# A change to a kernel

A Trainium2 kernel in raw Bass. Each change is traced through the code before it is run; then its result is given, and at the end why.

## The inputs

The reference program's inputs, by name, type and shape:

~~~text
L0_attn_hidden_states: float32 [4, 512, 512]
L0_attn_attention_mask: int32 [2, 1024]
L0_attn_ln_g: float32 [512]
L0_attn_ln_b: float32 [512]
L0_attn_Wq: float32 [512, 512]
L0_attn_bq: float32 [512]
L0_attn_Wqa: float32 [512, 512]
L0_attn_bqa: float32 [512]
L0_attn_Wk: float32 [512, 512]
L0_attn_bk: float32 [512]
L0_attn_Wka: float32 [512, 512]
L0_attn_bka: float32 [512]
L0_attn_Wv: float32 [512, 512]
L0_attn_bv: float32 [512]
L0_ffn_gate_w: int32 [2048, 512]
L0_ffn_gate_scale: float32 [2048]
L0_ffn_up_w: int32 [2048, 512]
L0_ffn_up_scale: float32 [2048]
L0_ffn_down_w: int32 [512, 2048]
L0_ffn_down_scale: float32 [512]
L1_attn_Wq: float32 [512, 2048]
L1_attn_Wk: float32 [512, 2048]
L1_attn_Wv: float32 [512, 2048]
L1_attn_Wz: float32 [512, 2048]
L1_attn_Wa: float32 [512, 16]
L1_attn_Wb: float32 [512, 16]
L1_attn_conv_q_w: float32 [2048, 4]
L1_attn_conv_k_w: float32 [2048, 4]
L1_attn_conv_v_w: float32 [2048, 4]
L1_attn_norm_w: float32 [2048]
L1_attn_Wout: float32 [2048, 512]
L1_ffn_Wg: float32 [8, 512, 512]
L1_ffn_Wu: float32 [8, 512, 512]
L1_ffn_Wd: float32 [8, 512, 512]
L1_ffn_Wr: float32 [512, 8]
L1_ffn_temperature: float32 [1]
~~~

## The kernel

This version passes the check below. Parts that the changes do not touch are left out, as marked.

~~~python
import math
from contextlib import ExitStack, contextmanager
import numpy as np
import concourse.bass as bass
from concourse import mybir
F32 = mybir.dt.float32
F32R = mybir.dt.float32r
I32 = mybir.dt.int32
ALU = mybir.AluOpType
ACT = mybir.ActivationFunctionType
AX = mybir.AxisListType
P = 128
BATCH, SEQ, HID = 4, 512, 512
TOK = BATCH * SEQ
KC = HID // P
NTT = TOK // P
TPB = SEQ // P
HEADS, HDIM, LAGS = 16, 128, 4
# ... lines 19 to 25 left out
def f32(ap):
    return ap.bitcast(F32)
def product(pe, out, left, right, first=True, last=True):
    n = len(left)
    for k in range(n):
# ... lines 31 to 33 left out
        done = pe.matmul(out, ll, rh, start=False, stop=last and k == n - 1)
    return done
# ... lines 36 to 44 left out
def wait_apart(eng, sem, value):
    eng.wait_ge(sem, value)
    if not isinstance(value, int):
        eng.nop(nofuse=True)
class Chain:
    def __init__(self, eng, sem, base=0, apart=False):
        self.eng, self.sem, self.n, self.base, self.apart = eng, sem, 0, base, apart
    def link(self, ins):
        ins.then_inc(self.sem, 1)
# ... lines 54 to 59 left out
class Norm(Part):
    def __init__(self, nc, ctx, name, mem, rows=None, banks=None, normalise=True, rms=None, store=None):
        sem = Sems(nc, name)
        self.mem, self.normalise, self.turn, self.rms, self.store = mem, normalise, banks is not None, rms, store
        self.rows = rows
        self.turned = banks and [b.rearrange("p (k n) -> p k n", n=P) for b in banks]
        small = lambda what, shape: ctx.enter_context(nc.sbuf_tensor(f"{name}_{what}", shape, F32))
        self.stats, self.mv = small("stats", [P, TPB, 6]), small("mv", [P, TPB, 2])
        self.std, self.rstd = small("std", [P, TPB]), small("rstd", [P, TPB])
        if rms:
            self.ms = small("ms", [P, NTT])
            self.saved, self.res, self.ssum = rms
            self.s_ms = sem("ms")
            self.s_root = sem("root")
# ... lines 74 to 78 left out
        self.s_std = sem("std")
        self.s_row = sem("row")
        self.s_xn = sem("xn")
        self.s_turn = sem("turn")
        self.s_hi = sem("hi")
        self.s_lo = sem("lo")
        self.s_store = sem("store")
    def row(self, g, t):
        return self.mem["x_tok"][:, bass.ds((g * TPB + t) * HID, HID)]
    def load(self, sp, g):
        for t in range(TPB):
            sp.dma_start(self.res[t], self.saved[:, bass.ds((g * TPB + t) * HID, HID)]).then_inc(self.s_res, 16)
# ... lines 91 to 93 left out
    def sync(self, sp):
        if self.rms:
            with sp.Fori(1, BATCH) as g:
                wait_apart(sp, self.s_sum, g * TPB)
                self.load(sp, g)
        if self.store is not None:
            with sp.Fori(0, BATCH) as g:
                wait_apart(sp, self.s_row, g * TPB + TPB)
                sp.dma_start(self.store.rearrange("(j p) n -> p j n", p=P)[:, bass.ds(g * TPB, TPB), :],
                             self.mem["x_tok"][:, bass.ds(g * (TPB * HID), TPB * HID)]
                             .rearrange("p (j n) -> p j n", n=HID)).then_inc(self.s_store, 16)
            sp.wait_ge(self.s_store, 16 * BATCH)
    def statistics(self, dve, g):
        if self.rms:
            wait_apart(dve, self.s_res, (g + 1) * (16 * TPB))
            for t in range(TPB):
                dve.scalar_tensor_tensor(self.row(g, t), self.row(g, t), self.ms[:, bass.ds(g * TPB + t, 1)],
                                         self.res[t], op0=ALU.mult, op1=ALU.add).then_inc(self.s_sum, 1)
            wait_apart(dve, self.s_sum, g * TPB + TPB)
        for t in range(TPB):
            dve.bn_stats(self.stats[:, t, :], self.row(g, t)).then_inc(self.s_stat, 1)
        wait_apart(dve, self.s_stat, g * TPB + TPB)
        for t in range(TPB):
# ... lines 117 to 141 stand in the diff
            dve.wait_ge(self.s_ms, 1)
# ... lines 143 to 166 stand in the diff
                           ALU.pow).then_inc(self.s_std, 1)
    def gpsimd(self, pool):
        half = self.mem["minus_half"]
        if self.rms:
            pool.wait_ge(self.s_ms, 2)
            pool.tensor_tensor(self.ms[:, :], self.ms[:, :], half[:, 0:NTT], ALU.pow).then_inc(self.s_root, 1)
        if self.normalise:
            with pool.Fori(0, BATCH) as g:
                self.root(pool, g)
    def scalar(self, act):
        if self.turn:
            with act.Fori(0, BATCH) as g:
                for t in range(TPB):
# ... lines 180 to 185 stand in the diff
                for t in range(TPB):
                    pe.wait_ge(self.s_xn, g * TPB + (t + 1))
                    pe.wait_ge(self.s_lo, g * TPB + (t + 1))
                    for k in range(KC):
                        last = pe.transpose(self.turned[t][:, k, :], self.rows[t][:, k * P:(k + 1) * P],
                                            self.mem["ident"][:, :])
                    last.then_inc(self.s_turn, 1)
            pe.wait_ge(self.s_lo, NTT + TPB)
def gated_units(nc, name, mem, w_gate, w_up, w_down, units, before, name_after, scales=None, expert_weight=None,
                store=None):
    x_tok, xT_hi, xT_lo = mem["x_tok"], mem["xT_hi"], mem["xT_lo"]
    quantised = scales is not None
    with phase(nc) as ctx:
        sem = Sems(nc, name)
        def sb(what, shape, dt=F32):
            return ctx.enter_context(nc.sbuf_tensor(f"{name}_{what}", shape, dt))
        def bank(what):
            return ctx.enter_context(nc.psum_tensor(f"{name}_{what}", [P, 512], F32))
# ... lines 204 to 219 left out
        U = [bank(f"U{r}") for r in range(2)]
        D = [bank(f"D{r}") for r in range(TPB)]
# ... lines 222 to 233 left out
        s_acc = sem("acc")
        spare = [flat[1][m][:, k * HID:(k + 1) * HID] for m in range(3) for k in range(W // HID)]
        spare += [t[:, :] for t in (*gated, *inner)]
        s_ahead = sem("ahead")
        ahead = before(ctx, spare, [w_hi[1][0][:, k * HID:(k + 1) * HID] for k in range(2)],
                       [b[:, :] for b in (*D, *G, *U)])
        after = Norm(nc, ctx, name_after, mem, store=store)
        NB = 2
        CH = FPU * BATCH
# ... lines 243 to 247 left out
        def weight_split_hi(act, pair, u, p):
            for m in range(3):
                if quantised:
                    act.wait_ge(s_deq, u * 3 + (m + 1))
                elif m == 0:
                    act.wait_ge(s_raw[p], pair * 48 + 48)
                act.activation(w_hi[p][m][:, :], flat[p][m], ACT.Copy).then_inc(s_whi, 1)
        with nc.Block() as block:
            @block.sync
            def _(sp):
# ... lines 258 to 260 left out
                def load(u, p):
                    for m, w in enumerate((w_gate, w_up, w_down)):
                        src = w[u, :, :] if isinstance(u, int) else w[bass.ds(u, 1), :, :].rearrange("a p n -> (a p) n")
                        sp.dma_start(raw[p][m][:, :], src).then_inc(s_raw[p], 16)
                for part in ahead:
                    part.early(sp)
                load(0, 0)
                for part in ahead:
                    part.sync(sp)
# ... lines 270 to 275 left out
                after.sync(sp)
            @block.tensor
            def _(pe):
                for part in ahead:
                    part.tensor(pe)
                pe.sem_inc(s_ahead, 1)
                pe.sem_inc(s_d, 2 * TPB)
                def gate_up(u, t, p):
# ... lines 284 to 286 left out
                    for f in range(FPU):
                        r = u * CH + (t * FPU + f)
                        pe.wait_ge(s_h, r + 1)
                        cols = slice(t * SEQ, (t + 1) * SEQ)
                        for m, (out, done) in enumerate(((G, s_g), (U, s_u))):
                            left = [(w_hi[p][m][:, k * UNIT + f * P:k * UNIT + (f + 1) * P],
                                     w_lo[p][m][:, k * UNIT + f * P:k * UNIT + (f + 1) * P]) for k in range(KC)]
                            right = [(xT_hi[:, k, cols], xT_lo[:, k, cols]) for k in range(KC)]
                            product(pe, out[f][:, :], left, right).then_inc(done, 1)
                def down(u, t, p):
                    s = u * BATCH + t
                    pe.wait_ge(s_hlo, s * FPU + 2 + FPU)
                    for tt in range(TPB):
                        pe.wait_ge(s_acc, s * TPB + (tt + 1))
# ... lines 301 to 305 left out
                def body(i, last):
                    steps = [(2 * i + p, t, p) for p in range(2) for t in range(BATCH)]
                    for n, step in enumerate(steps):
                        if n + 1 < len(steps):
                            gate_up(*steps[n + 1])
                        elif not last:
                            gate_up(2 * i + 2, 0, 0)
                        down(*step)
                rotated(pe, lambda: gate_up(0, 0, 0), body)
            @block.scalar
# ... lines 316 to 325 stand in the diff
                        r = u * CH + (t * FPU + f)
                        act.wait_ge(s_g, r + 1)
                        wait_apart(act, s_h, r + 1)
                        if quantised:
                            sc = scale_gate[:, bass.ds(u * FPU + f, 1)]
                            act.activation(gated[f][:, :], G[f][:, :], ACT.Silu, scale=sc).then_inc(s_silu, 1)
# ... lines 332 to 334 left out
                        act.wait_ge(s_d, (u * BATCH + t) * TPB + TPB)
                        act.activation(in_hi[t % 2][:, f, :], inner[f][:, :], ACT.Copy).then_inc(s_hhi, 1)
                def body(i, last):
                    for p in range(2):
                        for t in range(BATCH):
                            step(2 * i + p, t, p)
                            if t == 1 and not (last and p):
                                act.wait_ge(s_d, (2 * i + p) * (BATCH * TPB) + 2 * TPB)
                                weight_split_hi(act, i + p, 2 * i + p + 1, 1 - p)
                rotated(act, lambda: None, body)
            @block.gpsimd
            def _(pool):
                pool.sem_inc(s_hlo, 2)
                def weight_split_lo(u, p):
                    for m in range(3):
                        pool.wait_ge(s_whi, u * 3 + (m + 1))
                        pool.tensor_tensor(w_lo[p][m][:, :], flat[p][m], f32(w_hi[p][m][:, :]),
                                           ALU.subtract).then_inc(s_wlo, 1)
                for part in ahead:
                    part.gpsimd(pool)
                weight_split_lo(0, 0)
                def body(i, last):
                    for p in range(2):
                        for t in range(BATCH):
                            for f in range(FPU):
                                r = (2 * i + p) * CH + (t * FPU + f)
                                pool.wait_ge(s_hhi, r + 1)
                                pool.tensor_tensor(in_lo[t % 2][:, f, :], inner[f][:, :],
# ... lines 363 to 370 stand in the diff
                dve.sem_inc(s_h, NB)
                dve.sem_inc(s_acc, TPB)
                def dequantise(pair, p):
                    dve.wait_ge(s_raw[p], pair * 48 + 48)
                    for m in range(2):
                        dve.tensor_scalar(flat[p][m], raw[p][m][:, :], 128.0, None,
                                          ALU.subtract).then_inc(s_deq, 1)
                    for f in range(FPU):
                        last = dve.scalar_tensor_tensor(flat[p][2][:, f * HID:(f + 1) * HID],
                                                        raw[p][2][:, f * HID:(f + 1) * HID], 128.0,
                                                        scale_down[:, :], op0=ALU.subtract, op1=ALU.mult)
                    last.then_inc(s_deq, 1)
                def inner_chunks(u, t, p):
                    for f in range(FPU):
# ... lines 385 to 388 left out
                        if quantised:
                            ins = dve.scalar_tensor_tensor(inner[f][:, :], U[f][:, :],
                                                           scale_up[:, bass.ds(u * FPU + f, 1)], gated[f][:, :],
                                                           op0=ALU.mult, op1=ALU.mult)
                        else:
                            ins = dve.tensor_tensor(inner[f][:, :], U[f][:, :], gated[f][:, :], ALU.mult)
                        ins.then_inc(s_h, 1)
                def add(u, t, p, e):
                    for tt in range(TPB):
                        s = (u * BATCH + t) * TPB + tt
                        dve.wait_ge(s_d, s + 2 * TPB + 1)
                        dve.wait_ge(s_acc, s + 1)
                        j = t * TPB + tt
                        row = x_tok[:, j * HID:(j + 1) * HID]
                        if expert_weight is None:
                            ins = dve.tensor_tensor(row, D[tt][:, :], row, ALU.add)
                        else:
                            ins = dve.scalar_tensor_tensor(row, D[tt][:, :],
                                                           expert_weight[:, bass.ds(e + j * EXPERTS, 1)], row,
                                                           op0=ALU.mult, op1=ALU.add)
                        ins.then_inc(s_acc, 1)
                if quantised:
                    dve.wait_ge(s_const, 48)
# ... lines 412 to 417 stand in the diff
                        if n + 1 < len(steps):
                            inner_chunks(*steps[n + 1])
                        elif not last:
# ... lines 421 to 430 stand in the diff
        eng.wait_ge(sem, value)
def pooled_attention(nc, mem, x, w, biases):
    x_tok, ident = mem["x_tok"], mem["ident"]
    NAMES = ("q", "qa", "k", "ka", "v")
    SCALE = 1.0 / math.sqrt(HID)
    with phase(nc) as ctx:
        sem = Sems(nc, "pool")
        def sb(what, shape, dt=F32):
            return ctx.enter_context(nc.sbuf_tensor(f"pool_{what}", shape, dt))
# ... lines 440 to 452 left out
        stats, mv = sb("stats", [P, TPB, 6]), sb("mv", [P, TPB, 2])
        var, rstd = sb("var", [P, TPB]), sb("rstd", [P, TPB])
# ... lines 455 to 457 left out
        turned = [ctx.enter_context(nc.psum_tensor(f"pool_turned{j}", [P, TPB, P], F32)) for j in range(2)]
# ... lines 459 to 489 left out
        def place(kind, b, m):
# ... lines 491 to 493 left out
            return n if isinstance(b, int) and b == 0 else FRONT + (b - 1) * SLOT + 2 * KC + n
        def in_slots(eng, prologue, slot):
            prologue()
            with eng.Fori(0, BATCH - 1) as i:
                slot(i, i + 1)
            slot(BATCH - 1, None)
        with nc.Block() as block:
            @block.sync
            def _(sp):
                view = x_tok[:, :].rearrange("p (j n) -> p j n", n=HID)
                def row(b):
                    sp.dma_start(view[:, b * TPB:(b + 1) * TPB, :],
                                 x[b, :, :].rearrange("(j p) n -> p j n", p=P)).then_inc(s_x, 16)
                    sp.wait_ge(s_x, (b + 1) * 16)
# ... lines 508 to 511 left out
                row(0)
                for n in ORDER[1:]:
                    weight(n)
                for b in range(1, BATCH):
                    row(b)
            @block.tensor
            def _(pe):
# ... lines 519 to 529 left out
                def turn(b):
                    pe.wait_ge(s_n1, b * N1 + N1)
                    for k in range(KC):
                        until(pe, s_hf, b * KC + (k - 1))
                        for t in range(TPB):
                            last = pe.transpose(turned[k % 2][:, t, :], xn[:, t, k * P:(k + 1) * P], ident[:, :])
# ... lines 536 to 572 left out
            def _(act):
# ... lines 574 to 578 left out
                def split_hi(n):
                    act.wait_ge(s_raw[n], 16)
                    act.activation(w_hi[n][:, :, :], staging[n][:, :, :], ACT.Copy).then_inc(s_whi, 1)
# ... lines 582 to 584 left out
                def turn(b, first=False):
                    for k in range(KC):
# ... lines 587 to 593 left out
                        act.activation(h_hi[:, k, :], hf[k % 2][:, :], ACT.Copy).then_inc(s_hhi, 1)
                def queries_and_keys(b, first=False):
                    for m in range(KC):
# ... lines 597 to 603 left out
                        act.activation(m_hi[:, m, :], qf[:, m, :], ACT.Copy).then_inc(s_qhi, 1)
# ... lines 605 to 609 left out
                def exponentials(kind, b, column, free_sem, free_value):
                    for m in range(KC):
                        src = bank(kind, b, m)
                        if free_sem is not None:
# ... lines 614 to 616 left out
                def split_mixed(b):
                    for m in range(KC):
                        act.wait_ge(s_p1, b * ROW + (m + 1) * 6)
                        act.wait_ge(s_mm, place("qa", b, KC - 1) + 1)
                        act.activation(m_hi[:, m, :], mixed[:, m, :], ACT.Copy).then_inc(s_mhi, 1)
# ... lines 622 to 642 left out
            def _(pool):
                def weight_lo(at):
                    n = ORDER[at]
                    pool.wait_ge(s_whi, at + 1)
                    pool.tensor_tensor(w_lo[n][:, :, :], staging[n][:, :, :], f32(w_hi[n][:, :, :]),
                                       ALU.subtract).then_inc(s_wlo_p, 1)
                def split_lo(hi_sem, lo_sem, hi, lo, src, b):
                    for m in range(KC):
                        pool.wait_ge(hi_sem, b * KC + (m + 1))
                        pool.tensor_tensor(lo[:, m, :], src(m), f32(hi[:, m, :]), ALU.subtract).then_inc(lo_sem, 1)
                def root(b, steps, n, src, out, done):
                    pool.wait_ge(steps, b * n + 3 * TPB)
                    pool.tensor_tensor(out[:, :], src[:, :], mem["minus_half"][:, 0:TPB], ALU.pow).then_inc(done, 1)
# ... lines 656 to 674 left out
            def _(dve):
                dve.sem_inc(s_p2, 1)
                dve.sem_inc(s_add, 2)
                def row(b, t):
                    return x_tok[:, (b * TPB + t) * HID:(b * TPB + t + 1) * HID] if isinstance(b, int) else \
                        x_tok[:, bass.ds(b * (TPB * HID) + t * HID, HID)]
                def weight_lo(at):
                    n = ORDER[at]
                    dve.wait_ge(s_whi, at + 1)
                    dve.tensor_tensor(w_lo[n][:, :, :], staging[n][:, :, :], f32(w_hi[n][:, :, :]),
                                      ALU.subtract).then_inc(s_wlo_d, 1)
                def first_norm(b, first=False):
                    wait_apart(dve, s_x, b * 16 + 16)
                    at = b * N1
                    for t in range(TPB):
                        dve.bn_stats(stats[:, t, :], row(b, t)).then_inc(s_n1, 1)
                    for t in range(TPB):
                        wait_apart(dve, s_n1, at + (t + 1))
                        dve.bn_aggr(mv[:, t, :], stats[:, t, :]).then_inc(s_n1, 1)
                    for t in range(TPB):
                        dve.wait_ge(s_n1, at + (TPB + t + 1))
                        dve.tensor_scalar(var[:, t:t + 1], mv[:, t, 1:2], LN_EPS, None, ALU.add).then_inc(s_n1, 1)
# ... lines 697 to 699 left out
                    for t in range(TPB):
                        dve.tensor_scalar(xn[:, t, :], row(b, t), mv[:, t, 0:1], rstd[:, t:t + 1],
                                          ALU.subtract, ALU.mult).then_inc(s_n1, 1)
                def pooling(kind, b, m, sem_, at, gain, by, out):
# ... lines 704 to 706 left out
                    chain.link(dve.tensor_tensor_scan(cum[:, :], ones[:, :].to_broadcast([P, SEQ]), e[:, :], 0.0, ALU.mult, ALU.add))
                    chain.link(dve.reciprocal(cum[:, :], cum[:, :]))
                    chain.link(dve.tensor_tensor(e[:, :], e[:, :], cum[:, :], ALU.mult))
                    chain.link(dve.tensor_tensor(e[:, :], e[:, :], gain, ALU.mult))
                    chain.link(dve.tensor_tensor_scan(cum[:, :], ones[:, :].to_broadcast([P, SEQ]), e[:, :], 0.0, ALU.mult, ALU.add))
                    chain.link(dve.tensor_tensor(out, cum[:, :], by, ALU.mult))
# ... lines 713 to 721 left out
                def second_norm(b):
                    at = b * N2
                    for t in range(TPB):
                        dve.wait_ge(s_b, b * TPB + (t + 1))
                        dve.tensor_tensor(row(b, t), row(b, t), back[t % 2][:, :], ALU.add).then_inc(s_add, 1)
                        wait_apart(dve, s_add, b * TPB + (t + 3))
                        dve.bn_stats(stats2[:, t, :], row(b, t)).then_inc(s_n2, 1)
# ... lines 729 to 735 left out
                    for t in range(TPB):
                        dve.tensor_scalar(row(b, t), row(b, t), mv2[:, t, 0:1], rstd2[:, t:t + 1],
                                          ALU.subtract, ALU.mult).then_inc(s_n2, 1)
# ... lines 739 to 746 left out
                def slot(b, nxt):
                    if nxt is not None:
# ... lines 749 to 751 left out
                    if nxt is not None:
                        first_pooling(nxt)
                in_slots(dve, prologue, slot)
class Projection(Part):
    def __init__(self, nc, ctx, name, mem, w, n, by_token, n_tok, parts, plain, banks, by_feature=None):
        sem = Sems(nc, name)
        self.mem, self.w, self.n, self.n_tok = mem, w, n, n_tok
        self.by_token, self.by_feature = by_token, by_feature
        (self.w_hi, self.w_lo), (self.w_f, self.rows) = parts, plain
        self.prod, self.turned = banks
        self.s_w, self.s_hi, self.s_lo = sem("w"), sem("hi"), sem("lo")
# ... lines 763 to 766 left out
        self.s_out = sem("out")
    def early(self, sp):
        sp.dma_start(self.w_f, self.w).then_inc(self.s_w, 16)
    def early_scalar(self, act):
        act.wait_ge(self.s_w, 16)
        act.activation(self.w_hi, self.w_f, ACT.Copy).then_inc(self.s_hi, 1)
    def gpsimd(self, pool):
        pool.wait_ge(self.s_hi, 1)
        pool.tensor_tensor(self.w_lo, self.w_f, f32(self.w_hi), ALU.subtract).then_inc(self.s_lo, 1)
    def sync(self, sp):
        if self.by_feature is not None:
            with sp.Fori(0, BATCH) as b:
                wait_apart(sp, self.s_r, b + 1)
                sp.dma_start(self.by_feature[:, bass.ds(b * SEQ, SEQ)], self.rows[0:self.n, :]).then_inc(self.s_out, 16)
            sp.wait_ge(self.s_out, 16 * BATCH)
    def vector(self, dve):
        n = self.n_tok
        with dve.Fori(0, BATCH) as b:
            wait_apart(dve, self.s_t, b + 1)
            dve.tensor_copy(self.by_token[:, bass.ds(b * (TPB * n), TPB * n)].rearrange("p (t n) -> p t n", n=n),
                            self.turned.rearrange("p (t n) -> p t n", n=P)[:, :, 0:n]).then_inc(self.s_c, 1)
        dve.wait_ge(self.s_c, BATCH)
    def scalar(self, act):
        for b in range(BATCH):
            act.wait_ge(self.s_p, b + 1)
            if b:
                act.wait_ge(self.s_t, b)
                if self.by_feature is not None:
                    act.wait_ge(self.s_out, 16 * b)
            act.activation(self.rows, self.prod, ACT.Copy).then_inc(self.s_r, 1)
    def tensor(self, pe):
        xT_hi, xT_lo = self.mem["xT_hi"], self.mem["xT_lo"]
        pe.wait_ge(self.s_lo, 1)
        for b in range(BATCH):
            cols = slice(b * SEQ, (b + 1) * SEQ)
            if b:
                pe.wait_ge(self.s_r, b)
            product(pe, self.prod, [(self.w_hi[:, k * P:(k + 1) * P], self.w_lo[:, k * P:(k + 1) * P]) for k in range(KC)],
                    [(xT_hi[:, k, cols], xT_lo[:, k, cols]) for k in range(KC)]).then_inc(self.s_p, 1)
# ... lines 806 to 808 left out
            for t in range(TPB):
                last = pe.transpose(self.turned[:, t * P:(t + 1) * P], self.rows[:, t * P:(t + 1) * P],
                                    self.mem["ident"][:, :])
            last.then_inc(self.s_t, 1)
        pe.wait_ge(self.s_c, BATCH)
def lagged_attention(nc, mem, w_heads, w_out, conv, norm_w, tables, band, lag_a, lag_b, saved, before):
    x_tok, xT_hi, xT_lo, ident = mem["x_tok"], mem["xT_hi"], mem["xT_lo"], mem["ident"]
    PAD = LAGS - 1
    BAND = P + PAD
    STEPS = HEADS * BATCH
    CONV = LAGS
    SPLIT_AT = {1: (0, 1), 2: (2, 3), 3: (4,)}
    with phase(nc) as ctx:
        sem = Sems(nc, "lag")
        def sb(what, shape, dt=F32):
            return ctx.enter_context(nc.sbuf_tensor(f"lag_{what}", shape, dt))
        def bank(what, shape=(P, SEQ)):
            return ctx.enter_context(nc.psum_tensor(f"lag_{what}", list(shape), F32))
# ... lines 827 to 850 left out
        ssum = mem["ssum"]
        A, B = bank("A"), bank("B")
        scores = bank("scores", (P, TPB, 256))
        NORM_AT = 160
        VT, O = bank("VT"), bank("O")
        OP = [bank(f"OP{j}") for j in range(2)]
        ahead = before(ctx, [t[:, :] for t in (*swapped, cq, ck, y, cv[0])], [wo_hi[1][:, :], wo_lo[1][:, :]],
# ... lines 858 to 865 stand in the diff
        s_sq, s_sk, s_sv, s_sz = sem("sq"), sem("sk"), sem("sv"), sem("sz")
        s_cqk = sem("cqk")
        s_cv = sem("cv")
        s_swap = [sem(f"swap_{n}") for n in "qk"]
        s_cos = sem("cos")
# ... lines 871 to 884 left out
        s_acc = sem("acc")
        def slots(eng, task):
            def slot(i, c):
                steps = []
                for lag in range(4):
                    ok = not isinstance(i, int) or 0 <= 8 * i + c - lag < STEPS
# ... lines 891 to 899 left out
        class Step:
            def __init__(self, i, c):
                if not isinstance(i, int):
                    self.s, self.head = i * 8 + c, i * 2 + c // BATCH
                else:
                    self.s, self.head = 8 * i + c, 2 * i + c // BATCH
                self.b, self.buf, self.wbuf = c % BATCH, c % 2, (c // BATCH) % 2
                self.known = isinstance(i, int)
            def past(self, eng, sem_, per=1, back=1):
                until(eng, sem_, (self.s - (back - 1)) * per)
            def past_apart(self, eng, sem_):
                self.past(eng, sem_)
                if not self.known:
                    eng.nop(nofuse=True)
            def now(self, eng, sem_, per=1, part=None):
                eng.wait_ge(sem_, self.s * per + (per if part is None else part))
        def next_head(st):
            return not st.known or st.head + 1 < HEADS
        def at(t, col):
            return t[:, bass.ds(col, 1)]
        with nc.Block() as block:
            @block.sync
            def _(sp):
                def load(head):
                    one = slice(head, head + 1) if isinstance(head, int) else bass.ds(head, 1)
                    sp.dma_start(raw[:, :, :, :].rearrange("p a k n -> p (a k n)"),
                                 w_heads[one, :, :].rearrange("a p n -> (a p) n")).then_inc(s_raw, 16)
                    sp.dma_start(raw_out[:, :], w_out[one, :, :].rearrange("a p n -> (a p) n")).then_inc(s_raw, 16)
                for part in ahead:
                    part.early(sp)
                load(0)
# ... lines 931 to 940 stand in the diff
                            wait_apart(sp, s_wlo, f.head * 5 + 5)
                            load(f.head + 1)
                        f.past_apart(sp, s_gate)
                        row = f.head + HEADS
                        src = lag_b[slice(row, row + 1) if isinstance(row, int) else bass.ds(row, 1),
                                    f.b * SEQ:(f.b + 1) * SEQ]
                        sp.dma_start(b_row[:, 0:SEQ], src.to_broadcast([P, SEQ])).then_inc(s_b, 16)
                        for n, c in enumerate((cq, ck)):
                            f.now(sp, s_cqk, 8, 7 + n)
                            if not f.known:
# ... lines 951 to 957 left out
            def _(pe):
                def projection(st, n, out, done):
                    cols = slice(st.b * SEQ, (st.b + 1) * SEQ)
                    product(pe, out[:, :],
                            [(w_hi[st.wbuf][:, n, k, :], w_lo[st.wbuf][:, n, k, :]) for k in range(KC)],
                            [(xT_hi[:, k, cols], xT_lo[:, k, cols]) for k in range(KC)]).then_inc(done, 1)
                def out_projection(st, tiles):
                    for t in tiles:
                        pe.wait_ge(s_acc, st.s * TPB + (t + 1))
# ... lines 967 to 1032 left out
                for part in ahead:
                    part.tensor(pe)
                pe.wait_ge(s_init, 2)
                slots(pe, task)
            @block.scalar
            def _(act):
                def split_hi(head, buf, mats):
                    act.wait_ge(s_raw, head * 32 + 32)
                    for n in mats:
                        if n < 4:
# ... lines 1043 to 1052 stand in the diff
                    if f:
                        for n, (done, src, out) in enumerate(((s_q, A, s_sq), (s_k, B, s_sk))):
                            f.now(act, done)
                            f.past(act, s_cqk, 8, 2)
                            act.activation(act_in[n][f.buf][:, PAD:], src[:, :], ACT.Silu).then_inc(out, 1)
                    if l2:
# ... lines 1059 to 1061 left out
                        for t in range(TPB):
                            last = act.activation(o_tok[:, t, :], O[:, t * HDIM:(t + 1) * HDIM], ACT.Copy,
# ... lines 1064 to 1077 left out
                    if l2:
# ... lines 1079 to 1090 left out
                        act.activation(y_hi[:, :], y[:, :], ACT.Copy).then_inc(s_yhi, 1)
# ... lines 1092 to 1096 left out
                    if l1:
# ... lines 1098 to 1100 left out
                        for t in range(TPB):
                            last = act.activation(values[:, t, :], VT[:, t * P:(t + 1) * P], ACT.Copy,
                                                  scale=rnorm[l1.buf][:, TPB + t:TPB + t + 1])
                        last.then_inc(s_val, 1)
                    if f and f.b and next_head(f):
# ... lines 1106 to 1111 left out
                        split_hi(f.head + 1, 1 - f.wbuf, SPLIT_AT[f.b])
                slots(act, task)
            @block.gpsimd
            def _(pool):
                def split_lo(head, buf, mats):
                    for n in mats:
                        pool.wait_ge(s_whi, head * 5 + (n + 1))
                        if n < 4:
                            pool.tensor_tensor(w_lo[buf][:, n, :, :], raw[:, n, :, :], f32(w_hi[buf][:, n, :, :]),
                                               ALU.subtract).then_inc(s_wlo, 1)
                        else:
                            pool.tensor_tensor(wo_lo[buf][:, :], raw_out[:, :], f32(wo_hi[buf][:, :]),
                                               ALU.subtract).then_inc(s_wlo, 1)
                for part in ahead:
                    part.gpsimd(pool)
                split_lo(0, 0, range(5))
                pool.wait_ge(s_const, 64)
                def task(f, l1, l2, l3):
                    if f:
                        f.past(pool, s_s, 1, 2)
                        for n, (c, out) in enumerate(((cq, rot_q[f.buf][:, 0:SEQ]), (ck, rot_k[f.buf][:, :]))):
                            f.now(pool, s_cqk, 8, 7 + n)
                            pool.tensor_tensor(out, c[:, :], cos_sin[:, 0, :], ALU.mult).then_inc(s_cos, 1)
                    if l2:
                        l2.now(pool, s_yhi)
                        pool.tensor_tensor(y_lo[:, :], y[:, :], f32(y_hi[:, :]), ALU.subtract).then_inc(s_ylo, 1)
                    if l1:
                        l1.now(pool, s_n2)
                        pool.tensor_tensor(rnorm[l1.buf][:, :], norm2[:, :], mem["minus_half"][:, 0:2 * TPB],
                                           ALU.pow).then_inc(s_rn, 1)
                        l1.now(pool, s_p1)
                        pool.tensor_tensor(prob[:, :, :], prob[:, :, :],
                                           band_t[:, :].unsqueeze(1).to_broadcast([P, TPB, BAND]),
# ... lines 1145 to 1156 stand in the diff
                        dve.memset(act_in[n][p][:, 0:PAD], 0.0)
                for p in range(2):
                    dve.memset(rot_q[p][:, SEQ:], 0.0)
# ... lines 1160 to 1167 stand in the diff
                    x = src[:, j:j + SEQ]
                    if j == 0:
                        return dve.tensor_scalar(out, x, wj, None, ALU.mult)
                    return dve.scalar_tensor_tensor(out, x, wj, out, op0=ALU.mult, op1=ALU.add)
                def task(f, l1, l2, l3):
                    if f:
# ... lines 1174 to 1191 left out
                    if l2:
                        l2.now(dve, s_ot)
                        l2.now(dve, s_sz)
                        dve.scalar_tensor_tensor(y[:, :], O[:, :], at(norm_t, l2.head), y[:, :],
                                                 op0=ALU.mult, op1=ALU.mult).then_inc(s_y, 1)
                    if l3:
                        for t in range(TPB):
                            row = x_tok[:, (l3.b * TPB + t) * HID:(l3.b * TPB + t + 1) * HID]
                            dve.wait_ge(s_op, l3.s * TPB + (t + 1))
                            dve.wait_ge(s_acc, l3.s * TPB + (t + 1))
                            dve.tensor_tensor(row, OP[t % 2][:, :], row, ALU.add).then_inc(s_acc, 1)
                    if f:
                        for n, (rot, sw) in enumerate(((rot_q[f.buf][:, 0:SEQ], swapped[0]),
                                                       (rot_k[f.buf][:, :], swapped[1]))):
                            f.now(dve, s_swap[n], 32)
                            dve.tensor_tensor(sw[:, :], sw[:, :], cos_sin[:, 1, :], ALU.mult).then_inc(s_rot, 1)
# ... lines 1208 to 1212 left out
                    if l1:
                        l1.now(dve, s_s)
                        l1.past(dve, s_rn)
                        dve.tensor_scalar(norm2[:, :], scores[:, 0, NORM_AT:NORM_AT + 2 * TPB], 1e-24, None,
                                          ALU.max).then_inc(s_n2, 1)
                        l1.now(dve, s_gate)
# ... lines 1219 to 1224 stand in the diff
    def __init__(self, nc, ctx, logits, temperature, number):
        sem = Sems(nc, "route")
        def small(what, shape):
            return ctx.enter_context(nc.sbuf_tensor(f"route_{what}", shape, F32))[:, :]
        def tile(what):
            return small(what, [P, NTT * EXPERTS]).rearrange("p (j e) -> p j e", e=EXPERTS)
# ... lines 1231 to 1241 left out
    def scalar(self, act):
        act.wait_ge(self.s_t, 1)
        act.activation(self.inh, self.out, ACT.Sigmoid, scale=self.inv_t).then_inc(self.s_inh, 1)
        act.wait_ge(self.s_dist, 1)
        act.activation(self.dist, self.dist, ACT.Abs).then_inc(self.s_exp, 1)
        act.wait_ge(self.s_exp, 1)
        act.activation(self.wz, self.dist, ACT.Exp, scale=-1.0 / 0.1).then_inc(self.s_exp, 1)
        act.activation(self.fb, self.dist, ACT.Exp, scale=-1.0 / 0.3).then_inc(self.s_exp, 1)
    def vector(self, dve):
# ... lines 1251 to 1259 left out
        dve.tensor_scalar(dist, inh, CENTER, None, ALU.subtract).then_inc(self.s_dist, 1)
        step(dve.tensor_scalar(zone, inh, LOWER, None, ALU.is_ge))
        step(dve.scalar_tensor_tensor(zone, inh, UPPER, zone, op0=ALU.is_le, op1=ALU.mult))
        dve.wait_ge(self.s_exp, 3)
        step(dve.tensor_tensor(wz, wz, zone, ALU.mult))
# ... lines 1265 to 1267 left out
        for n in range(2):
            step(dve.tensor_reduce(best, left, AX.X, ALU.max))
            step(dve.tensor_tensor(key, left, over(best), ALU.is_ge))
            step(dve.scalar_tensor_tensor(key, key, -float(E),
                                          self.num.unsqueeze(1).to_broadcast([P, NTT, E]),
                                          op0=ALU.mult, op1=ALU.add))
            step(dve.tensor_reduce(best, key, AX.X, ALU.min))
            step(dve.tensor_tensor(picked, key, over(best), ALU.is_equal))
            if n == 0:
                step(dve.tensor_copy(both, picked))
                step(dve.scalar_tensor_tensor(left, picked, -4.0, left, op0=ALU.mult, op1=ALU.add))
            else:
                step(dve.tensor_tensor(both, both, picked, ALU.add))
        step(dve.tensor_tensor(fb, fb, both, ALU.mult))
# ... lines 1282 to 1284 left out
        step(dve.tensor_tensor(fb, fb, over(total), ALU.mult))
        step(dve.tensor_scalar(some, none, -1.0, 1.0, ALU.mult, ALU.add))
        step(dve.tensor_tensor(wz, wz, over(some), ALU.mult))
        step(dve.tensor_tensor(fb, fb, over(none), ALU.mult))
# ... lines 1289 to 1292 left out
        step(dve.tensor_tensor(out, wz, over(total), ALU.mult))
def program(nc, a, out):
    lag_b = nc.dram_tensor("lag_b_scratch", [2 * HEADS, TOK], F32, kind="Internal").ap()
    saved = nc.dram_tensor("residual_scratch", [P, NTT * HID], F32, kind="Internal").ap()
    with ExitStack() as ctx:
        mem = {}
        for name, shape in (("x_tok", [P, NTT * HID]), ("ident", [P, P]), ("minus_half", [P, NTT])):
            mem[name] = ctx.enter_context(nc.sbuf_tensor(name, shape, F32))
        s_id = ctx.enter_context(nc.semaphore("s_ident"))
        with nc.Block() as block:
            @block.sync
            def _(sp):
                sp.dma_start(mem["ident"][:, :], a["identity"]).then_inc(s_id, 16)
                sp.wait_ge(s_id, 16)
            @block.vector
            def _(dve):
                dve.memset(mem["minus_half"][:, :], -0.5)
        pooled_attention(nc, mem, a["x"], {n: a["w_" + n] for n in ("q", "qa", "k", "ka", "v")}, a["columns"])
        for name in ("xT_hi", "xT_lo"):
            mem[name] = ctx.enter_context(nc.sbuf_tensor(name, [P, KC, TOK], F32R))
        gated_units(nc, "dense", mem, a["dense_gate"], a["dense_up"], a["dense_down"], INNER // UNIT,
                    lambda ctx, plain, parts, banks: [Norm(nc, ctx, "turn0", mem, plain[0:TPB], banks[0:TPB],
                                                            normalise=False)],
                    "norm1",
                    scales=(a["dense_gate_scale"], a["dense_up_scale"], a["dense_down_scale"].to_broadcast([P, HID])))
        with nc.sbuf_tensor("lag_a", [P, NTT * HEADS], F32) as lag_a, nc.sbuf_tensor("ssum", [P, NTT * HEADS], F32) as ssum:
            mem["ssum"] = ssum
            def before_heads(ctx, plain, parts, banks):
                return [Norm(nc, ctx, "turn1", mem, plain[0:TPB], banks[0:TPB], normalise=False),
                        Projection(nc, ctx, "factors", mem, a["head_factors"], 2 * HEADS, lag_a[:, :], HEADS,
                                   parts, plain[TPB:], banks[TPB:], by_feature=lag_b)]
            lagged_attention(nc, mem, a["head_weights"], a["head_out"], a["conv"], a["head_norm"], a["rotation"],
                             a["band"], lag_a[:, :], lag_b, saved, before_heads)
            with nc.sbuf_tensor("expert_weight", [P, NTT * EXPERTS], F32) as expert_weight:
                def before_experts(ctx, plain, parts, banks):
                    return [Norm(nc, ctx, "norm2", mem, plain[0:TPB], banks[0:TPB], rms=(saved, plain[-TPB:], ssum[:, :])),
# ... lines 1329 to 1393 left out
~~~

## The check

Each version is built for the chip and then run in the instruction-level simulator with its race detector on. The run must end, and the outputs must be finite and agree with the reference within bounds. A version can fail by a data race, a semaphore race, a deadlock, NaN or inf, wrong values, a read of memory that it has not written, or a refusal by the build. The simulator fills memory that was never written with NaN and refuses most reads of bytes that still belong to an earlier tile. The race detector takes semaphore waits and drains, with what follows from them, as order. Queue order serves between TensorE's matmuls and transposes, except in the row-tile case below; on another engine it does not order a compute instruction's write after an earlier compute instruction's read, whatever the distance. It also counts as data races, when nothing orders them, two engines on one PSUM bank and 32-partition quadrant, reads included; two matmuls from different row tiles of one tiling mode into one bank and quadrant; and two Pool instructions in which different Q7 cores both read or both write the same 16 partitions, the cores being counted from each operand's start partition. A wait on an engine's compute instruction covers its earlier compute instructions. Most reads of SBUF or PSUM bytes last written under another tensor's name are refused, padding included.

## Change 1, to the kernel above

~~~diff
--- before.py
+++ after.py
@@ -117,25 +117,16 @@
             dve.bn_aggr(self.mv[:, t, :], self.stats[:, t, :]).then_inc(self.s_aggr, 1)
         wait_apart(dve, self.s_aggr, g * TPB + TPB)
         dve.tensor_scalar(self.std[:, :], self.mv[:, :, 1], LN_EPS, None, ALU.add).then_inc(self.s_var, 1)
-    def normalised(self, dve, g):
+    def normalised(self, dve, g, t, out):
+        return dve.tensor_scalar(out, self.row(g, t), self.mv[:, t, 0:1], self.rstd[:, t:t + 1],
+                                 ALU.subtract, ALU.mult)
+    def put(self, dve, g, t):
         if self.normalise:
-            wait_apart(dve, self.s_std, g + 1)
-        outs = [(self.row, self.s_row)] if self.normalise else []
-        if self.turn:
-            if not isinstance(g, int) or g:
-                wait_apart(dve, self.s_lo, g * TPB + TPB)
-            outs.insert(0, (lambda g, t: self.rows[t], self.s_xn))
-        for out, done in outs:
-            for t in range(TPB):
-                if self.normalise:
-                    ins = dve.tensor_scalar(out(g, t), self.row(g, t), self.mv[:, t, 0:1], self.rstd[:, t:t + 1],
-                                            ALU.subtract, ALU.mult)
-                else:
-                    ins = dve.tensor_copy(out(g, t), self.row(g, t))
-                ins.then_inc(done, 1)
+            self.normalised(dve, g, t, self.rows[t]).then_inc(self.s_xn, 1)
+        else:
+            dve.tensor_copy(self.rows[t], self.row(g, t)).then_inc(self.s_xn, 1)
     def vector(self, dve):
-        if self.turn:
-            dve.sem_inc(self.s_lo, TPB)
+        dve.sem_inc(self.s_lo, TPB)
         if self.rms:
             dve.tensor_reduce(self.ms[:, :], self.ssum.rearrange("p (j h) -> p j h", h=HEADS), AX.X,
                               ALU.add).then_inc(self.s_ms, 1)
@@ -143,24 +134,33 @@
             dve.tensor_scalar(self.ms[:, :], self.ms[:, :], 1.0 / (HEADS * HDIM), RMS_EPS,
                               ALU.mult, ALU.add).then_inc(self.s_ms, 1)
             dve.wait_ge(self.s_root, 1)
-        def group(g, last):
-            self.normalised(dve, g)
-            if not last and self.normalise:
-                self.statistics(dve, g + 1)
-            if self.turn:
-                for t in range(TPB):
-                    wait_apart(dve, self.s_hi, g * TPB + (t + 1))
-                    cols = bass.ds((g * TPB + t) * P, P)
-                    dve.tensor_tensor(self.mem["xT_lo"][:, :, cols], self.turned[t],
-                                      f32(self.mem["xT_hi"][:, :, cols]), ALU.subtract).then_inc(self.s_lo, 1)
+        def remainder(g, t):
+            wait_apart(dve, self.s_hi, g * TPB + (t + 1))
+            cols = bass.ds((g * TPB + t) * P, P)
+            dve.tensor_tensor(self.mem["xT_lo"][:, :, cols], self.turned[t],
+                              f32(self.mem["xT_hi"][:, :, cols]), ALU.subtract).then_inc(self.s_lo, 1)
         if self.normalise:
             self.statistics(dve, 0)
+            dve.wait_ge(self.s_std, 1)
+        for t in range(TPB):
+            self.put(dve, 0, t)
         with dve.Fori(0, BATCH - 1) as g:
-            group(g, False)
-        group(BATCH - 1, True)
+            if self.normalise:
+                self.statistics(dve, g + 1)
+            for t in range(TPB):
+                remainder(g, t)
+                if self.normalise:
+                    if t == 0:
+                        dve.wait_ge(self.s_std, g + 2)
+                    wait_apart(dve, self.s_row, g * TPB + (t + 1))
+                self.put(dve, g + 1, t)
+        for t in range(TPB):
+            remainder(BATCH - 1, t)
     def rows_done(self, dve, g):
         self.statistics(dve, g)
-        self.normalised(dve, g)
+        dve.wait_ge(self.s_std, g + 1)
+        for t in range(TPB):
+            self.normalised(dve, g, t, self.row(g, t)).then_inc(self.s_row, 1)
     def root(self, pool, g):
         wait_apart(pool, self.s_var, g + 1)
         pool.tensor_tensor(self.rstd[:, :], self.std[:, :], self.mem["minus_half"][:, 0:TPB],
@@ -180,6 +180,8 @@
                     wait_apart(act, self.s_turn, g * TPB + (t + 1))
                     cols = bass.ds((g * TPB + t) * P, P)
                     act.activation(self.mem["xT_hi"][:, :, cols], self.turned[t], ACT.Copy).then_inc(self.s_hi, 1)
+                    if self.normalise:
+                        act.activation(self.row(g, t), self.rows[t], ACT.Copy).then_inc(self.s_row, 1)
     def tensor(self, pe):
         if self.turn:
             with pe.Fori(0, BATCH) as g:
@@ -316,10 +318,11 @@
             def _(act):
                 if quantised:
                     act.wait_ge(s_const, 48)
-                weight_split_hi(act, 0, 0, 0)
+                ahead[0].scalar(act)
                 for part in ahead:
                     part.early_scalar(act)
-                for part in ahead:
+                weight_split_hi(act, 0, 0, 0)
+                for part in ahead[1:]:
                     part.scalar(act)
                 def step(u, t, p):
                     for f in range(FPU):
@@ -363,8 +366,10 @@
                                                    f32(in_hi[t % 2][:, f, :]), ALU.subtract).then_inc(s_hlo, 1)
                             if t == 1 and not (last and p):
                                 weight_split_lo(2 * i + p + 1, 1 - p)
-                            if last and p:
-                                after.root(pool, t)
+                            if last and p and t:
+                                after.root(pool, t - 1)
+                    if last:
+                        after.root(pool, BATCH - 1)
                 rotated(pool, lambda: None, body)
             @block.vector
             def _(dve):
@@ -412,6 +417,9 @@
                     dequantise(0, 0)
                 for part in ahead:
                     part.vector(dve)
+                def rows_done(u, t):
+                    dve.wait_ge(s_acc, (u * BATCH + t) * TPB + 2 * TPB)
+                    after.rows_done(dve, t)
                 def body(i, last):
                     steps = [(2 * i + p, t, p) for p in range(2) for t in range(BATCH)]
                     for n, (u, t, p) in enumerate(steps):
@@ -421,10 +429,11 @@
                             inner_chunks(2 * i + 2, 0, 0)
                         if quantised and t == 0 and not (last and p):
                             dequantise(i + p, 1 - p)
+                        if last and p and t:
+                            rows_done(u, t - 1)
                         add(u, t, p, i)
-                        if last and p:
-                            dve.wait_ge(s_acc, (u * BATCH + t) * TPB + 2 * TPB)
-                            after.rows_done(dve, t)
+                    if last:
+                        rows_done(u, BATCH - 1)
                 rotated(dve, lambda: inner_chunks(0, 0, 0), body)
 def until(eng, sem, value):
     if not isinstance(value, int) or value > 0:
@@ -858,8 +867,8 @@
                        [t[:, :] for t in (VT, O, *OP, A, B)])
         s_const = sem("const")
         s_init = sem("init")
-        s_rows = sem("rows")
         s_save = sem("save")
+        s_zero = sem("zero")
         s_raw = sem("raw")
         s_whi, s_wlo = sem("whi"), sem("wlo")
         s_q, s_k, s_v, s_z = sem("q"), sem("k"), sem("v"), sem("z")
@@ -931,10 +940,9 @@
                 for t, src in ((cos_sin[:, :, :].rearrange("p a n -> p (a n)"), tables), (band_t[:, :], band),
                                (conv_t[:, :], conv), (norm_t[:, :], norm_w)):
                     sp.dma_start(t, src).then_inc(s_const, 16)
+                sp.dma_start(saved, x_tok[:, :]).then_inc(s_save, 16)
                 for part in ahead:
                     part.sync(sp)
-                sp.wait_ge(s_rows, 1)
-                sp.dma_start(saved, x_tok[:, :]).then_inc(s_save, 16)
                 def task(f, l1, l2, l3):
                     if f:
                         if f.b == 0 and next_head(f):
@@ -1043,10 +1051,11 @@
                             act.activation(w_hi[buf][:, n, :, :], raw[:, n, :, :], ACT.Copy).then_inc(s_whi, 1)
                         else:
                             act.activation(wo_hi[buf][:, :], raw_out[:, :], ACT.Copy).then_inc(s_whi, 1)
-                split_hi(0, 0, range(5))
+                ahead[0].scalar(act)
                 for part in ahead:
                     part.early_scalar(act)
-                for part in ahead:
+                split_hi(0, 0, range(5))
+                for part in ahead[1:]:
                     part.scalar(act)
                 act.wait_ge(s_init, 2)
                 def task(f, l1, l2, l3):
@@ -1145,12 +1154,14 @@
                                            ALU.mult).then_inc(s_p2, 1)
                     if f and f.b and next_head(f):
                         split_lo(f.head + 1, 1 - f.wbuf, SPLIT_AT[f.b])
+                    if f and f.known and f.s == 1:
+                        pool.wait_ge(s_save, 16)
+                        pool.memset(x_tok[:, :], 0.0).then_inc(s_zero, 1)
                 slots(pool, task)
             @block.vector
             def _(dve):
                 for part in ahead:
                     part.vector(dve)
-                dve.sem_inc(s_rows, 1)
                 dve.sem_inc(s_acc, 2)
                 for n in range(3):
                     for p in range(2):
@@ -1160,8 +1171,6 @@
                 dve.memset(b_row[:, SEQ:], 0.0)
                 dve.memset(ones[:, :], 1.0).then_inc(s_init, 1)
                 dve.tensor_scalar(lag_a, lag_a, 0.5, None, ALU.mult).then_inc(s_init, 1)
-                dve.wait_ge(s_save, 16)
-                dve.memset(x_tok[:, :], 0.0)
                 dve.wait_ge(s_const, 64)
                 def tap(n, st, src, out, j):
                     wj = at(conv_t, st.head * (3 * LAGS) + (n * LAGS + j))
@@ -1219,6 +1228,8 @@
                         l1.past(dve, s_o)
                         dve.scalar_tensor_tensor(prob[:, :, :], gate[:, :, :], 1.0, scores[:, :, 0:BAND],
                                                  op0=ALU.add, op1=ALU.mult).then_inc(s_p1, 1)
+                    if f and f.known and f.s == 2:
+                        dve.wait_ge(s_zero, 1)
                 slots(dve, task)
 class Route(Part):
     CENTER, LOWER, UPPER = 1.0 / math.e, 0.5 - math.log(4.0 / 3.0), 0.5
~~~

### Trace

1. Hunks in order.
- Norm.normalised/put/vector: `rows[t]` is filled by `put`. `statistics(g + 1)` stays ahead of the remainders, and `put(g + 1, t)` now follows `remainder(g, t)`. `s_lo` gets TPB unconditionally. `rows_done` is rewritten.
- Norm.scalar: ACT copies `rows[t]` into x_tok `row(g, t)` and increments `s_row`.
- gated_units ACT: `ahead[0].scalar` comes before `early_scalar` and `weight_split_hi`.
- gated_units Pool and DVE: `root` and `rows_done` come one step later.
- lagged_attention: `s_rows` is gone and `s_zero` is new. The `saved` DMA is issued before `part.sync`. ACT is reordered. The x_tok memset moves from DVE to Pool at f.s == 1, and DVE waits `s_zero` after slot 2. DVE's `wait_ge(s_save, 16)` is removed.

2. Counts in Norm.vector. DVE puts group 0: s_xn = 4. PE waits s_xn 1..4 and s_lo 1..4, which the initial 4 meets. Trip g=0: remainder(0,t) waits s_hi t+1 and raises s_lo to 5..8. put(1,t) makes s_xn 5..8. PE for group 1 waits s_lo 5..8. Trip g=2 puts group 3, and the tail gives remainder(3,t). Total s_lo is 4+16 = 20, equal to `pe.wait_ge(self.s_lo, NTT + TPB)`. The counts agree.

3. Is `mv` overwritten while put(g) may still read it? bn_aggr of g+1 comes after `wait_apart(dve, self.s_stat, ...)`, a wait on DVE's own bn_stats issued after put(g), so it covers those reads. `std` is rewritten after DVE has waited s_std g+1 (1 before the loop, g+2 at t==0). Pool rewrites `rstd` after s_var g+2, which DVE signals after put(g). All three are ordered.

4. Is `rows[t]` reused too early? With normalise, DVE waits s_row g*4+t+1, from ACT's copy, and ACT had waited s_turn, so the PE read is covered too. Without normalise, remainder's wait on s_hi carries s_turn. ACT writes row(g,t) only after s_turn, which follows s_xn, so DVE has finished reading that row. The next statistics touches row(g+1) only.

5. The last ACT copy, row(3,3), comes after hi(3,3), so the s_hi = 16 wait does not cover it. Who touches x_tok next? DVE `add` follows `inner_chunks(0,0,0)`, which consumes `gated` from ACT's Silu, issued later than the copy. The exact wait is in left-out lines 385 to 388. For rows[3], a following Projection makes PE wait s_r from ACT before `s_ahead`. The experts' list is partly left out, but Route needs logits. The turn0 and turn1 parts do not normalise, so they make no such copy.

6. rms loads: SP waits s_sum g*4 for g = 1..3. DVE's statistics(g+1) needs s_res (g+2)*64, and s_sum (g+1)*4 was already reached in the preceding statistics. There is no cycle.

7. The later rows_done, last unit, step t=2. DVE order is inner_chunks(3), rows_done(1), add(2). Pool order is in_lo(2), root(1), in_lo(3), root(2). Root(1) needs s_var 2 from rows_done(1), hence inner_chunks(3). That needs gate_up(3), which PE issues after down(1). Down(1) needs in_lo(1) and add(0), both earlier. Silu(3) needs in_hi(2), hence down(0). No cycle exists. After the loops rows_done(3) meets root(3), so there are four of each. rows_done waits s_acc (u*4+t)*4+8, which is the initial 4 plus all adds of that step.

8. ACT reordering. `early_scalar` now follows Norm.scalar, which needs PE and DVE Norm work, and in norm2 Pool and SP Norm work too. Pool's Projection.gpsimd waits s_hi only after Norm.gpsimd. PE needs the projection's s_lo only after its Norm part. dequantise(0,0) precedes the parts on DVE. No cycle appears.

9. The Pool memset of x_tok. It waits s_save 16, so the DMA read is finished. DVE's turn1 reads precede DVE's s_cqk increments, on which Pool waits in slot 1. The first DVE add to x_tok is l3 in slot 3, after `dve.wait_ge(s_zero, 1)` at the end of slot 2. Memset is legal on Pool for SBUF. The zeroing is ordered on both sides.

10. What else did the removed `dve.wait_ge(s_save, 16)` order? Formerly SP ran every `part.sync(sp)`, then waited s_rows, then issued the save. Projection.sync ends with `sp.wait_ge(self.s_out, 16 * BATCH)`. DVE's s_save wait therefore also meant that all four by_feature DMAs had landed. Now the save is issued before part.sync and DVE does not wait for it at all.

11. Which bytes do those DMAs read? `self.rows[0:self.n, :]`, where `(self.w_f, self.rows) = plain` is `plain[TPB:]`. The list given is `(*swapped, cq, ck, y, cv[0])`: plain[0:4] is swapped[0], swapped[1], cq, ck; w_f = y; rows = cv[0]. So the b=3 DMA reads cv[0] partitions 0..31 once s_r = 4. Projection.scalar waits s_out only up to 48, so the fourth DMA is awaited by SP alone.

12. Who writes cv[0] next? Step 0 has buf 0, and `tap(2, ...)` on DVE is the v convolution, whose output is the cv buffer. Does a wait through SP stand before it? `dve.wait_ge(s_const, 64)` covers DMAs issued before part.sync, and completion of one DMA says nothing of a later one. Projection.vector waits s_t and s_c: PE and DVE work, which can end while the DMA still reads. s_init is DVE's own. In task, the printed SP-dependent wait is `f.now(dve, s_swap[n], 32)`, after the l2 and l3 parts. The q/k taps that feed the swap come earlier, in left-out lines 1174 to 1191. The v taps most likely stand there too, behind s_sv from ACT. Whether ACT waited s_b before s_sv is also left out; the printed gate use is in l1, one slot later, so nothing visible requires it.

13. Are the other spare buffers exposed? cq and ck were read by PE before s_turn, and DVE followed that through s_hi. swapped is written by SP's DMA, after its own s_out wait. y was read by ACT and Pool before the PE product. lag_b is read by SP after s_out = 64. Only cv[0] lost its order.

14. Weighing. The Norm rewrite, the delayed rows_done and the x_tok zeroing hold on the printed lines. The save hunk drops the only visible edge from the last by_feature DMA read to DVE's first write of cv[0]. An unordered read and write of SBUF would be reported by the race detector. The doubt is that the v taps' place and ACT's s_b wait are unseen. The forecast is a data race on cv[0] at the start of lagged attention.

Verdict before the run: it fails with a data race (chance of passing: 30 in 100).

### Result

The version failed with a data race.

~~~text
RaceCondition: Single-core race (core 0)
WRITE(lag_cv0) without proper synchronization with prior op READ(lag_cv0) that updates factors_out to 64, but this WRITE only waited on factors_out >= 48 since its last clear or decrement (16 increments before that are not counted). The prior op is SDMA packets on HWDGE queue of SP (qSPDynamicHW) engines 0,1,2,3,4,5,6,7,8,9,10,11,12,13,14,15 (#49 on engine 0).
Prior Instruction I-4772 :  SP DMACopy out=[dt.float32@lag_b_scratch_set:R[SP_tmp_4770][[2048, 32], [1, 512]], R64[SP_bcreg1_lo:SP_bcreg1_hi]] in=[dt.float32@lag_cv0_set:[[512, 32], [1, 512]], R64[SP_bcreg1_lo:SP_bcreg1_hi]] queue=qSPDynamicHW mode=Copy oob_is_err=True cce_op=AluOpType.bypass single_packet=False ant_dge_precooked=True  update:S[factors_out]+=16
Current Instruction I-8884 : DVE TensorScalarPtr wait:S[lag_sv]>=1 out=[dt.float32@lag_cv0_set:[[512, 128], [1, 512]]] in=[dt.float32@lag_siluv0_set:[[515, 128], [1, 512]], dt.float32@lag_conv_set+8:[[192, 128], [1, 1]]] op0=AluOpType.mult reverse0=False op1=AluOpType.bypass reverse1=False apply_transpose=False is_tensor_scalar_addr=False is_scalar_tensor_tensor=False is_tensor_tensor_scan=False negate_second_output=False  update:S[lag_cv]++1
~~~

## Trying a fix

Steps 10 to 12 found this fault: I-4772 is the fourth by_feature DMA, reaching factors_out 64, and I-8884 is the first v tap on lag_cv0, ordered only behind 48. Projection.vector must wait for all 64, where the same part owns the semaphore.

~~~diff
--- before.py
+++ after.py
@@ -796,4 +796,6 @@
                             self.turned.rearrange("p (t n) -> p t n", n=P)[:, :, 0:n]).then_inc(self.s_c, 1)
         dve.wait_ge(self.s_c, BATCH)
+        if self.by_feature is not None:
+            dve.wait_ge(self.s_out, 16 * BATCH)
     def scalar(self, act):
         for b in range(BATCH):
~~~

DVE reaches 64 on `s_out` before any tap, so the last read of cv[0] is complete. The fourth DMA needs only ACT's fourth `s_r`, and DVE has already signalled `s_c`, so no cycle arises. A Projection without `by_feature` gets no wait. The early save and the Pool memset stay. The remaining risk is a later fault, in the experts' phase or the delayed `rows_done`, that the first one hid. Chance of passing: 84 in 100.

The patched version passed the check.

The run confirms that the edge from the fourth `by_feature` DMA to DVE was missing and that no second fault shows in the simulator; the patched version was not run on a chip. The patch cures the fault and keeps every hunk. It gives up the overlap of DVE's setup memsets with that DMA. A wait on the Projection's `s_out` beside `dve.wait_ge(s_const, 64)` would keep that overlap (not run).

## Why change 1 failed

The deciding rule is the Trainium skill's, from its page "DMA: Bandwidth & Descriptors": only the full completion count shows that a DMA is finished. Before the change, `dve.wait_ge(s_save, 16)` implied it, because SP issued the save only after `sp.wait_ge(self.s_out, 16 * BATCH)`. A chip has no order here either. If the tap overtook the read, wrong rows would reach `lag_b`. That is possible harm, with timing deciding (not run).

The trace in hindsight. Steps 10 to 12 decided it. Steps 11 and 12 hold, and step 10 holds but for its last clause, that DVE does not wait for the save at all. DVE waits for it through Pool: `pool.wait_ge(s_save, 16)` stands before the memset that raises `s_zero`, and DVE waits for `s_zero` after slot 2. That is too late for the tap of slot 0, and the save no longer follows the wait on `s_out`. Step 12 left open where the v taps stand and what ACT waits for. Those lines stay unprinted, but the message shows that the first v tap waits on `lag_sv` and that nothing before it carries `factors_out` beyond 48. Step 13's "Only cv[0] lost its order" is supported by the patched version, which adds only the `s_out` wait and passes. Steps 5 and 8 also leaned on unseen lines, and the same pass supports them in the simulator.

To carry over. When a change moves a DMA ahead of other work on its queue or drops a wait on it, list what that wait implied about earlier waits of the issuing engine, and check every scratch buffer lent to that work for its next writer.
